# A change to a kernel

A Trainium2 kernel in raw Bass. Each change is traced through the code before it is run; then its result is given, and at the end why.

## The inputs

From the reference program:

~~~python
kernel_name = 'mk_conv_attn_hybrid_d4_conv_nchw512_r4_70652c'
~~~

The reference program's inputs, by name, type and shape:

~~~text
x: float32 [16, 128, 28, 28]
L0_conv_first_factor: float32 [32, 128]
L0_conv_core_tensor: float32 [32, 32, 3, 3]
L0_conv_last_factor: float32 [128, 32]
L0_conv_bias: float32 [128]
L1_conv_w_sieve1: float32 [128, 128]
L1_conv_w_sieve2: float32 [128, 128]
L1_conv_w_source: float32 [128, 128]
L1_conv_w_lin: float32 [128, 128]
L2_attn_Wq: float32 [128, 128]
L2_attn_Wk: float32 [128, 128]
L2_attn_Wv: float32 [128, 128]
L2_attn_Wo: float32 [128, 128]
L2_ffn_Ws: float32 [128, 8]
L2_ffn_bs: float32 [8]
L2_ffn_W1: float32 [8, 128, 512]
L2_ffn_b1: float32 [8, 512]
L2_ffn_W2: float32 [8, 512, 128]
L2_ffn_b2: float32 [8, 128]
L3_attn_w_qkv: float32 [128, 384]
L3_attn_b_qkv: float32 [384]
L3_attn_w_out: float32 [128, 128]
L3_attn_b_out: float32 [128]
L3_ffn_gate_weight: float32 [16, 128]
L3_ffn_w1: float32 [16, 512, 128]
L3_ffn_w2: float32 [16, 128, 512]
~~~

## The kernel

This version passes the check below. Parts that the changes do not touch are left out, as marked.

~~~python
import numpy as np
import concourse.bass as bass
from concourse import mybir
from contextlib import ExitStack
fp32 = mybir.dt.float32
bf16 = mybir.dt.bfloat16
i32 = mybir.dt.int32
ALU = mybir.AluOpType
ACT = mybir.ActivationFunctionType
AX = mybir.AxisListType
P = 128
B = 16
HW = 28
S = HW * HW
# ... lines 15 to 18 left out
class Chain:
    def __init__(self, eng, sem, first, per_turn):
        self.eng, self.sem, self.first, self.per_turn, self.n = eng, sem, first, per_turn, 0
# ... lines 22 to 25 left out
    def done(self):
        assert self.n == self.per_turn, (self.n, self.per_turn)
class Mem:
    def __init__(self, nc, stack, stage):
        self.nc, self.stack, self.stage, self.sems = nc, stack, stage, []
        stack.callback(self.clear)
    def sb(self, name, shape, dt=fp32):
        return self.stack.enter_context(self.nc.sbuf_tensor(f"{self.stage}_{name}", shape, dt))
    def ps(self, name, shape, dt=fp32):
        return self.stack.enter_context(self.nc.psum_tensor(f"{self.stage}_{name}", shape, dt))
    def sem(self, name):
        self.sems.append(self.nc.alloc_semaphore(f"{self.stage}_{name}"))
        return self.sems[-1]
# ... lines 39 to 42 left out
def conv_stage(nc, a, R):
# ... lines 44 to 46 left out
    with ExitStack() as stack:
        m = Mem(nc, stack, "conv")
        ft3 = m.sb("ft3", [P, KW, RQ])
        core = m.sb("core", [RQ, KW, KW * RQ])
# ... lines 51 to 61 left out
        both = range(2)
# ... lines 63 to 98 left out
        s_ch = [m.sem(f"chain{y}") for y in both]
# ... lines 100 to 119 left out
        with nc.Block() as block:
# ... lines 121 to 184 left out
            def _(dve):
# ... lines 186 to 195 left out
                LINKS = (5, 7)
# ... lines 197 to 258 left out
MROWS = 3
PIECES = 3
Q_SLOTS = (0, 0, 1, 1, 0, 2)
K_SLOTS = (0, 1, 0, 1, 2, 0)
D_HEADS, D_DIM = 16, 8
V16 = 4 * (P + D_DIM)
SEG = 256
# ... lines 266 to 277 left out
def attn_inputs(nc, a, R, qd, kd, vd, names, dilated):
    heads, dim = (D_HEADS, D_DIM) if dilated else (A_HEADS, A_DIM)
    chunks = D_CHUNKS if dilated else [(c * P, P) for c in range(S // P)]
    with ExitStack() as stack:
# ... lines 282 to 309 left out
        s_xc = m.sem("centred_ready")
# ... lines 311 to 338 left out
        with nc.Block() as block:
# ... lines 340 to 391 left out
            def _(pe):
# ... lines 393 to 398 left out
                def norm_steps(n, first):
                    if not first:
                        pe.wait_ge(s_xcc, n)
                    product(center, R[:, n, :], pc).then_inc(s_xc, 1)
# ... lines 403 to 470 left out
            def _(dve):
# ... lines 472 to 479 left out
                def norm_xc(n, first=False):
                    dve.wait_ge(s_xc, n + 1)
# ... lines 482 to 531 left out
class Turn:
    def __init__(self, e, lo=None, half=None):
        self.e, self.lo, self.half = e, e if lo is None else lo, e // 2 if half is None else half
# ... lines 535 to 537 left out
    def plus(self, n):
        return Turn(self.e + n, self.lo + n, self.half + (self.lo + n) // 2 - self.lo // 2)
    @property
    def side(self):
        return self.lo % 2
    def wait(self, eng, sem, f):
# ... lines 544 to 562 stand in the diff
        for x in self.of.get(t.lo, self.of["mid"]):
            if x[0] in self.rotate:
                out.append((x, self.base(t.lo, t.e) + n, (self.base(t.lo, t.lo) + n) % 2, self.base(t.lo, t.lo) + n))
                n += 1
            else:
                out.append((x, None, None, None))
        return out
    def run(self, eng, do, peel=1, lead=0):
        last = self.images - 1
        first = 1 + 2 * lead
        for e in range(-1, first):
            do(Turn(e))
        pairs = (last - 1) // 2 - (peel - 1) - lead
        with eng.Fori(0, pairs) as i:
            for c in (first, first + 1):
                do(Turn.looped(i, c))
        for e in range(first + 2 * pairs, self.images + 1):
            do(Turn(e))
# ... lines 581 to 583 left out
NCH = S // TOK
FF = 512
class Experts:
    def __init__(self, experts, picks):
        self.n, self.picks = experts, picks
        least = T * picks // TILE
        self.tiles = (least + experts - 1 + 1) // 2 * 2
        self.spare = self.tiles - least
        self.rows = self.n * REGION + self.spare * TILE
GELU = Experts(8, 1)
SILU = Experts(16, 2)
NEWTON = 3
class Links(Chain):
    def link(self, ins):
        self.n += 1
        ins.then_inc(self.sem, 1)
    def ready(self):
        if self.n:
            self.eng.wait_ge(self.sem, self.first + self.n)
class Router:
    def __init__(self, nc, m, a, R, ex, weight, bias, xs, keep, ident=None):
        self.nc, self.a, self.R, self.ex, self.xs = nc, a, R, ex, xs
        self.weight, self.bias = weight, bias
        E, K = ex.n, ex.picks
        self.place, self.region = keep["place"], keep["region"]
        self.posa, self.gates, self.gates_t = keep.get("posa"), keep.get("gates"), keep.get("gates_t")
# ... lines 610 to 613 left out
        self.before = m.sb("r_before", [TOK, P], bf16)
# ... lines 615 to 643 left out
        self.den = m.sb("r_den", [TOK, NCH])
        if K == 2:
            self.w1 = m.sb("r_w1", [TOK, NCH])
            self.w2 = m.sb("r_w2", [TOK, NCH])
            self.s_gd = m.sem("r_gates_stored")
            self.gate = m.sb("r_gate", [TOK, NCH, E])
# ... lines 650 to 656 left out
        self.s_xc = m.sem("r_rows_centred")
        self.s_sq = m.sem("r_squares_ready")
        self.s_rs = m.sem("r_rstd_ready")
        self.s_xt = m.sem("r_rows_ready")
        self.s_oh = m.sem("r_picks_ready")
        self.s_df = m.sem("r_differences_ready")
        self.s_dfe = m.sem("r_difference_exps_ready")
# ... lines 664 to 677 stand in the diff
        return t[0:TOK, :].rearrange("k (o e) -> k o e", o=1).broadcast_to([TOK, NCH, self.ex.n])
    def sp_setup(self, sp):
        E = self.ex.n
        loads = [(self.center[:], self.a["center"]), (self.w[:], self.a[self.weight]), (self.xc[:, 0, :], self.a["before"]),
                 (self.rev[:], self.a[f"rev{E}"]), (self.place[0][:], self.a[f"region{E}"])]
        if self.ex.picks == 1:
            loads.append((self.lbias[:], self.a[self.bias].broadcast_to([P, E])))
        for dst, src in loads:
            sp.dma_start(dst, src).then_inc(self.s_w, 16)
# ... lines 687 to 693 stand in the diff
        if im.lo == 0:
            pe.wait_ge(self.s_w, self.WEIGHTS)
            nc.tensor.matmul(rot[:, 0, 0:E], self.center[:], self.w[:], start=True, stop=True).then_inc(self.s_wp, 1)
            pe.wait_ge(self.s_wc, 1)
# ... lines 698 to 705 left out
        self.nc.vector.memset(self.ones[:], 1.0)
        self.nc.vector.tensor_copy(self.before[:], self.xc[:, 0, :]).then_inc(self.s_set, 1)
    def dve_router(self, dve, im, rot):
# ... lines 709 to 720 stand in the diff
    def pool_square(self, pool, im):
        pool.wait_ge(self.s_xc, im.e + 1)
        if im.lo >= 2:
            pool.wait_ge(self.s_sct[im.side], self.SCT * im.half)
        self.nc.gpsimd.tensor_tensor(self.xt[im.side][:], self.xc[:], self.xc[:], ALU.mult).then_inc(self.s_sq, 1)
    def pool_norm(self, pool, im):
# ... lines 727 to 735 stand in the diff
        ch.link(nc.vector.tensor_reduce(self.total[:], self.xt[im.side][:], AX.X, ALU.add))
        yield
        ch.ready()
# ... lines 739 to 774 left out
        if K == 1:
            nc.vector.tensor_copy(self.ohb[:], oh[:, 0]).then_inc(self.s_oh, 1)
            nc.vector.tensor_tensor(self.df[:], lg[:], self.over(self.top[:, 0, :]), ALU.subtract).then_inc(self.s_df, 1)
# ... lines 778 to 784 stand in the diff
        yield
    def dve_rsqrt(self, dve, ch):
        nc, y = self.nc, self.root
# ... lines 788 to 794 left out
        for n in range(NEWTON):
# ... lines 796 to 803 left out
            if n < NEWTON - 1:
# ... lines 805 to 821 left out
    def dve_ranks(self, dve, im, rot):
        nc, E = self.nc, self.ex.n
        nc.vector.tensor_tensor(self.slot[:], rot[0:TOK, 0, 0:NCH * E].rearrange("k (c e) -> k c e", e=E), self.each(self.place[im.side]), ALU.add)
        return nc.vector.tensor_tensor(self.place[1 - im.side][:], rot[:, 1, 0:E], self.place[im.side][:], ALU.add)
    def dve_positions(self, dve, im, ch):
        nc, K = self.nc, self.ex.picks
# ... lines 828 to 844 left out
    def dve_gates(self, dve, im, ch):
        nc = self.nc
        dve.wait_ge(self.s_dfe, im.e + 1)
        if self.ex.picks == 1:
            ch.ready()
            ch.link(nc.vector.tensor_reduce(self.den[:], self.dfe[:], AX.X, ALU.add))
            yield
            ch.ready()
            ch.link(nc.vector.reciprocal(self.gates[:, im.e, :], self.den[:]))
            return
        ch.ready()
        ch.link(nc.vector.tensor_scalar(self.den[:], self.dfe[:, :, 0], 1.0, None, ALU.add))
        yield
        ch.ready()
        ch.link(nc.vector.reciprocal(self.w1[:], self.den[:]))
# ... lines 860 to 870 left out
        nc.vector.tensor_tensor(self.gate[:], self.eq[:], self.sc[:], ALU.add).then_inc(self.s_gate, 1)
    def pe_gate(self, pe, im, rot):
        pe.wait_ge(self.s_gate, im.e + 1)
        for c in range(NCH):
            ins = self.nc.tensor.transpose(rot[0:self.ex.n, c // 4, c % 4 * TOK:(c % 4 + 1) * TOK], self.gate[:, c, :], self.ident[0:TOK, 0:TOK])
        return ins
    def dve_gate(self, dve, im, rot):
# ... lines 878 to 883 stand in the diff
        sp.dma_start(dst, self.image[0:self.ex.n, :]).then_inc(self.s_gd, 16)
    def sp_done(self, sp):
        sp.wait_ge(self.s_gd, 16 * B)
# ... lines 887 to 900 left out
def route_tail(nc, a, ex, xs, table, keep, stage, early, s_early, positions=None, counts=None):
    E, K, NT = ex.n, ex.picks, ex.tiles
    ROWS = ex.tiles // 2 if ex.tiles > P else ex.tiles
    GR = ex.tiles // ROWS
    place, posa = keep["place"][B % 2], keep.get("posa")
    with ExitStack() as stack:
# ... lines 907 to 923 left out
        both = m.sb("both", [P, 2, GR])
# ... lines 925 to 932 left out
        s_ch = m.sem("chain")
# ... lines 934 to 938 left out
        with nc.Block() as block:
# ... lines 940 to 967 left out
            def _(dve):
                nc.vector.memset(zrow[:], 0.0).then_inc(s_set, 1)
                dve.wait_ge(s_w, 16 * 4)
                ch = Chain(dve, s_ch, 0, 11 + (0 if K == 2 else 3 + 2 * (E - 1)))
                wide = lambda t: t[:, :].rearrange("o (u e) -> o u e", u=1).broadcast_to([P, GR, E])
                nc.vector.tensor_copy(fill[:], place[0:1, :]).then_inc(s_fill, 1)
                ch.link(nc.vector.tensor_tensor(tl[:], place[:], region[:], ALU.subtract))
# ... lines 975 to 1002 left out
def attention(nc, a, R, qd, kd, vd):
    HEADS4 = 4
    FULL = S // P
    LEFT = S - 32
    UI = 4 * (FULL * HEADS4 + 1)
# ... lines 1008 to 1024 left out
    def steps(finish, exps, maxima):
        out = []
        def score(n):
            if exps:
                out.append(("score", n))
            for x in range(BUN):
                at = weigh_after(x)
                if (exps and at == n) or (finish and at - UI == n):
                    out.append(("weigh", x))
            for ph in range(4):
                at = PH * (ph + 1) + 6
                if (exps and at == n) or (finish and at - UI == n):
                    out.append(("take", ph))
        for k in range(NMX):
            score(2 * k)
            if maxima:
                out.append(("max", k))
            score(2 * k + 1)
            if maxima and k == 31:
                out.append(("turn", 0))
            if exps and k == 6:
                out.append(("turn", 1))
            if finish:
                out += {5: [("compact",)], 9: [("den",)], 13: [("add",)]}.get(k, [])
            if exps and k == NMX // 2 + 2:
                out.append(("load", 0))
        if exps:
            out.append(("load", 1))
        return out
    pipe = Pipeline(steps, ("max", "turn", "compact", "den", "add"), B)
    def image_of(t, x):
        late = (x[0] == "weigh" and weigh_after(x[1]) >= UI) or x == ("take", 3) or x[0] in ("compact", "den", "add")
        return t.plus(-1) if late else t
    with ExitStack() as stack:
# ... lines 1059 to 1067 left out
        pick = m.sb("pick", [P, 16], bf16)
# ... lines 1069 to 1075 left out
        e_ = m.sb("exps", [P, NP, HS])
# ... lines 1077 to 1089 left out
        rot = [m.ps(f"rot{b}", [P, 2, BANK]) for b in two]
# ... lines 1091 to 1096 left out
        s_free = m.sem("rot_free")
# ... lines 1098 to 1104 left out
        s_ch = m.sem("max_chain")
# ... lines 1106 to 1112 left out
        with nc.Block() as block:
            @block.sync
            def _(sp):
# ... lines 1116 to 1129 left out
                def do(t):
# ... lines 1131 to 1133 left out
                    for (x, pos, b, lo) in pipe.turn(t):
                        if x == ("load", 0) and t.lo < B - 1:
                            t.wait(sp, s_o, lambda e: 4 * e)
                            load_v(nxt)
                        if x[0] == "turn":
                            g = x[1]
                            img = nxt if g == 0 else t
                            sp.wait_ge(s_free, pos + 1)
# ... lines 1142 to 1150 left out
            def _(pool):
# ... lines 1152 to 1155 left out
                def do(t):
                    for (x, pos, b, lo) in pipe.turn(t):
                        im = image_of(t, x)
                        if x[0] == "max" and x[1] in (GM - 1, NMX - 1):
                            g = x[1] // GM
                            pool.wait_ge(s_free, pos + 1)
# ... lines 1162 to 1170 left out
                        if x == ("take", 3):
                            pool.wait_ge(s_o, 4 * im.e + 4)
                            im.wait(pool, s_oc, lambda e: e)
# ... lines 1174 to 1179 left out
            def _(pe):
                def do(t):
                    nxt = t.plus(1)
                    for (x, pos, b, lo) in pipe.turn(t):
                        im = image_of(t, x)
                        if lo is not None and lo >= 2:
                            pe.wait_ge(s_free, pos - 1)
                        if x[0] == "score":
# ... lines 1188 to 1193 left out
                            t.wait(pe, s_ex, lambda e: UI * e + bank_left_by(t.side, n) + 1)
# ... lines 1195 to 1217 left out
                        if x[0] == "turn":
# ... lines 1219 to 1222 left out
                            rows = rot[b][0:MROWS * 4, 0, 0:FULL * P // 2].bitcast(bf16)
                            for c in range(FULL):
                                nc.tensor.transpose(rows[:, c * P:(c + 1) * P], mp[g][:, c, :, :].rearrange("k p h -> k (p h)"), ident[:])
                            nc.tensor.matmul(rot[b][0:MROWS * 4, 1, 0:16], mp[g][:, FULL, :, :].rearrange("k p h -> k (p h)"), pick[:], start=True, stop=True).then_inc(s_fill, 1)
                        if x[0] == "weigh":
# ... lines 1228 to 1232 left out
                            if c == 0:
                                t.wait(pe, s_o, lambda e: 4 * e + n // BPH)
# ... lines 1235 to 1246 left out
                        if x[0] == "den":
                            pe.wait_ge(s_free, pos_rec + 1)
# ... lines 1249 to 1252 left out
                        if x[0] == "add":
                            pe.wait_ge(s_free, pos_on + 1)
# ... lines 1255 to 1259 left out
            def _(act):
                def do(t):
                    for (x, pos, b, lo) in pipe.turn(t):
                        im = image_of(t, x)
                        if x[0] == "score":
                            n = x[1]
                            last = (n - NP) // PH * BPH + (n - NP) % PH // HEADS4
                            if (n - NP) % PH % HEADS4 == 0:
                                t.wait(act, s_av, lambda e: BUN * e + last + 1)
                            act.wait_ge(s_sc, UI * t.e + n + 1)
                            nc.scalar.activation(e_[:, n % NP, :], sbank[(n + t.side) % 3][:, 0:HS], ACT.Exp, scale=A_DIM ** -0.5).then_inc(s_ex, 1)
                        if x[0] == "take":
                            ph = x[1]
                            act.wait_ge(s_av, BUN * im.e + BPH * (ph + 1))
                            if ph == 0:
                                im.wait(act, s_oc, lambda e: e)
# ... lines 1276 to 1285 left out
            def _(dve):
# ... lines 1287 to 1290 left out
                def do(t):
                    nxt, prv = t.plus(1), t.plus(-1)
                    for (x, pos, b, lo) in pipe.turn(t):
                        if x == ("turn", 0):
                            nxt.wait(dve, s_mr[0], lambda e: 16 * MROWS * e)
                        if x == ("turn", 1):
                            t.wait(dve, s_mr[1], lambda e: 16 * MROWS * e)
                        if lo is not None:
                            dve.wait_ge(s_fill, pos + 1)
                        if x[0] == "max":
                            g, i = divmod(x[1], GM)
                            into = mx[:, g, i // HEADS4, i % HEADS4:i % HEADS4 + 1] if i < GM - 1 else mxl[:, g:g + 1]
                            nc.vector.tensor_reduce(into, rot[b][:, :, 0:HS], AX.XY, ALU.max).then_inc(s_free, 1)
                        if x[0] == "turn":
                            nc.vector.tensor_copy(mt[x[1]][:, 0:FULL * P], rot[b][0:MROWS * 4, 0, 0:FULL * P // 2].bitcast(bf16))
                            nc.vector.tensor_copy(mt[x[1]][:, FULL * P:S], rot[b][0:MROWS * 4, 1, 0:16]).then_inc(s_free, 1)
                        if x[0] == "compact":
                            nc.vector.reciprocal(rec[:], rot[b][:, 0, 0:BLK]).then_inc(s_free, 1)
                        if x[0] == "den":
                            dve.wait_ge(s_oc, prv.e + 1)
                            nc.vector.tensor_tensor(halves(on[:]), rot[b][:, :, 0:HS], halves(o_both[:]), ALU.mult).then_inc(s_free, 1)
                        if x[0] == "add":
                            r = halves(R[:, prv.e, :])
                            nc.vector.tensor_tensor(r, rot[b][:, :, 0:HS], r, ALU.add).then_inc(s_free, 1)
                pipe.run(dve, do)
OWN = 2 * SEG + 16
def dilated_inputs(nc, a, R, qd, kd, vd):
    with ExitStack() as stack:
# ... lines 1319 to 1340 left out
        s_xc = m.sem("centred_ready")
# ... lines 1342 to 1367 left out
        with nc.Block() as block:
# ... lines 1369 to 1404 left out
            def _(pe):
# ... lines 1406 to 1416 left out
                def norm_steps(n, first):
                    if not first:
                        pe.wait_ge(s_xcc, n)
                    centre(R[:, n, :], pc).then_inc(s_xc, 1)
# ... lines 1421 to 1478 left out
            def _(dve):
# ... lines 1480 to 1483 left out
                def norm_xc(n, first=False):
                    dve.wait_ge(s_xc, n + 1)
# ... lines 1486 to 1524 left out
                project(B - 1, PAIRS - 1, 1, True)
D_UN = 32
D_KR = QROWS + MROWS
# ... lines 1528 to 1538 stand in the diff
                out.append(("score", n))
            for gr in range(GROUPS):
                if (exps and 8 * gr + 10 == n) or (finish and 8 * gr + 10 - D_UN == n):
                    out.append(("weigh", gr))
                if (exps and 8 * gr + 13 == n) or (finish and 8 * gr + 13 - D_UN == n):
                    out.append(("take", gr))
        for h in range(D_HEADS):
            score(2 * h)
            if maxima:
                out.append(("max", h))
            score(2 * h + 1)
            if maxima and h == 9:
                out.append(("turn", 0))
            if exps and h == 2:
# ... lines 1553 to 1579 stand in the diff
        m = Mem(nc, stack, "dil")
        two = range(2)
        wo = m.sb("wo", [P, 3, P])
        b_out = m.sb("b_out", [P, 1])
# ... lines 1584 to 1595 left out
        v = [m.sb(f"v{s}", [P, 4, D_HEADS * (D_DIM + 1)]) for s in two]
        v16 = [m.sb(f"v16_{s}", [P, V16]) for s in two]
        e_ = m.sb("exps", [P, NP, BANK])
        e16 = m.sb("exps16", [P, 256])
        sm = m.sb("masked_scores", [16, 256])
        mx = m.sb("mx", [P, D_HEADS, 4])
        mx16 = m.sb("mx16", [16, D_HEADS])
        neg_rest = m.sb("neg_rest", [P, 2, 4, 8])
        neg16 = m.sb("neg16", [16, 2, D_HEADS])
# ... lines 1605 to 1618 left out
        rot = [m.ps(f"rot{b}", [P, 2, BANK]) for b in two]
# ... lines 1620 to 1628 left out
        s_free = m.sem("rot_free")
# ... lines 1630 to 1640 left out
        s_ch = m.sem("max_chain")
        LOADS = 16 * 2 * len(Q_SLOTS)
        router = Router(nc, m, a, R, SILU, "L3_router", None, xs, keep, ident32)
        WEIGHTS = 16 * 9
        with nc.Block() as block:
            @block.sync
            def _(sp):
# ... lines 1648 to 1665 left out
                router.sp_setup(sp)
                def do(t):
                    nxt = t.plus(1)
                    if t.lo < 0:
                        load_v(nxt)
                    for (x, pos, b, lo) in pipe.turn(t):
                        if x == ("load", 0) and t.lo < B - 1:
                            t.wait(sp, s_o, lambda e: 4 * e)
# ... lines 1674 to 1682 stand in the diff
                            sp.wait_ge(s_free, pos + 1)
                            for r in range(MROWS):
                                sp.dma_start(q[img.side][g][QROWS + r:QROWS + r + 1, :, :], mt[g][8 * r:8 * r + 8, :]).then_inc(s_mr[g], 16)
                        if x[0] == "load" and t.lo < B - 2:
# ... lines 1687 to 1689 left out
                            load(t.plus(2), g)
                pipe.run(sp, do, peel=2, lead=1)
                router.sp_done(sp)
            @block.gpsimd
            def _(pool):
# ... lines 1695 to 1699 left out
                router.pool_setup(pool)
                pool.wait_ge(s_zp, 1)
                pool.wait_ge(s_w, WEIGHTS)
                def do(t):
                    n = 6 * (t.e + 1)
                    for (x, pos, b, lo) in pipe.turn(t):
                        im = image_of(t, x)
                        def split(c, src, rest, piece, zero_):
                            ch = Chain(pool, s_ch, 9 * (t.e + 1) + 3 * c, 3)
# ... lines 1709 to 1711 left out
                            ch.done()
                            nc.gpsimd.tensor_tensor(piece(1), rest(1), zero_, ALU.add).then_inc(s_mp, 1)
                            pool.wait_ge(s_mp, n + 2 * c + 1)
                            nc.gpsimd.tensor_tensor(piece(2), rest(1), piece(1), ALU.subtract).then_inc(s_mp, 1)
                        if x[0] == "max" and x[1] in (7, 15):
                            g = x[1] // 8
                            pool.wait_ge(s_free, pos + 1)
# ... lines 1719 to 1727 stand in the diff
                            split(0, mx16[:, :].rearrange("k (g h) -> k g h", g=2), lambda r: neg16[:, r, :].rearrange("k (g h) -> k g h", g=2), lambda p: mp16[0:16, :, p, :], zero[0:16, 0:2, :])
                        if x[0] == "take":
                            gr = x[1]
                            pool.wait_ge(s_o, 4 * im.e + gr + 1)
                            if gr == 0:
                                im.wait(pool, s_oc, lambda e: 3 * e)
# ... lines 1734 to 1740 left out
                pipe.run(pool, do, lead=1)
                router.pool_done(pool)
            @block.tensor
            def _(pe):
                def do(t):
                    nxt = t.plus(1)
                    for (x, pos, b, lo) in pipe.turn(t):
                        im = image_of(t, x)
                        if lo is not None and lo >= 2:
                            pe.wait_ge(s_free, pos - 1)
                        if x[0] == "score":
# ... lines 1752 to 1758 left out
                            t.wait(pe, s_ex, lambda e: D_UN * e + bank_left_by(k) + 1)
# ... lines 1760 to 1774 left out
                        if x[0] == "max16":
                            pe.wait_ge(s_ld[nxt.side][1], LOADS * (nxt.half + 1))
                            for h in range(D_HEADS):
# ... lines 1778 to 1780 left out
                        if x[0] == "turn":
# ... lines 1782 to 1785 left out
                            rows = rot[b][0:MROWS * 8, 0, 0:SEG].bitcast(bf16)
                            for c in range(4):
                                nc.tensor.transpose(rows[:, c * P:(c + 1) * P], mp[g][:, c, :, :].rearrange("k p h -> k (p h)"), ident[:])
                            nc.tensor.transpose(rot[b][0:MROWS * 8, 1, 0:P // 2].bitcast(bf16), mp16[:, g, :, :].rearrange("k p h -> k (p h)"), ident[:]).then_inc(s_fill, 1)
                        if x[0] == "weigh":
# ... lines 1791 to 1794 left out
                            im.wait(pe, s_o, lambda e: 4 * e + gr)
# ... lines 1796 to 1802 left out
                        if x[0] == "compact":
# ... lines 1804 to 1808 left out
                            pos_rec = pos
                        if x[0] == "den":
                            pe.wait_ge(s_free, pos_rec + 1)
# ... lines 1812 to 1814 left out
                            pos_on = pos
                        if x[0] == "score16":
# ... lines 1817 to 1831 left out
                        if x[0] == "rows":
                            router.pe_rows(pe, im, rot[b]).then_inc(s_fill, 1)
                        if x[0] == "ranks":
                            router.pe_ranks(pe, im, rot[b]).then_inc(s_fill, 1)
                        if x[0] == "gate":
                            router.pe_gate(pe, im, rot[b]).then_inc(s_fill, 1)
                        if x[0] == "add":
                            pe.wait_ge(s_free, pos_on + 1)
# ... lines 1840 to 1844 left out
                pipe.run(pe, do, lead=1)
            @block.scalar
            def _(act):
                def do(t):
                    pos16 = None
                    for (x, pos, b, lo) in pipe.turn(t):
                        im = image_of(t, x)
                        if x[0] == "score":
                            k = x[1]
                            if k % 8 == 0:
                                t.wait(act, s_av, lambda e: 4 * e + k // 8 - 1)
                            act.wait_ge(s_sc, D_UN * t.e + k + 1)
                            nc.scalar.activation(e_[:, k % NP, :], sbank[k % 3][:], ACT.Exp, scale=D_DIM ** -0.5).then_inc(s_ex, 1)
                        if x[0] == "soft":
                            router.act_soft(act, im)
                        if x[0] == "score16":
                            pos16 = pos
                        if x[0] == "exp16":
                            act.wait_ge(s_free, pos16 + 1)
                            t.wait(act, s_on16, lambda e: e)
                            nc.scalar.activation(e16[0:16, :], sm[:], ACT.Exp, scale=D_DIM ** -0.5).then_inc(s_e16, 1)
                        if x[0] == "take":
                            gr = x[1]
                            act.wait_ge(s_av, 4 * im.e + gr + 1)
                            if gr == 0:
                                im.wait(act, s_oc, lambda e: 3 * e)
# ... lines 1871 to 1877 left out
                pipe.run(act, do, lead=1)
            @block.vector
            def _(dve):
# ... lines 1881 to 1890 left out
                router.dve_setup(dve)
                def do(t):
                    nxt, prv = t.plus(1), t.plus(-1)
                    for (x, pos, b, lo) in pipe.turn(t):
                        if x[0] == "rows":
                            router.dve_router(dve, prv, rot[b])
                        if lo is not None:
                            if x[0] == "turn":
                                (nxt if x[1] == 0 else t).wait(dve, s_mr[x[1]], lambda e: 16 * MROWS * e)
                            dve.wait_ge(s_fill, pos + 1)
                        if x[0] == "max":
                            nc.vector.tensor_reduce(mx[:, x[1], :], rot[b][:, :, :].rearrange("k s (q n) -> k (s q) n", n=SEG), AX.X, ALU.max).then_inc(s_free, 1)
                        if x[0] == "max16":
                            t.wait(dve, s_e16, lambda e: e)
                            nc.vector.tensor_tensor(sm[:], rot[b][0:16, 0, 0:256], mask_max[:], ALU.add).then_inc(s_free, 1)
                            dve.wait_ge(s_free, pos + 1)
                            nc.vector.tensor_reduce(mx16[:], sm[:, :].rearrange("k (h n) -> k h n", n=16), AX.X, ALU.max).then_inc(s_mx16, 1)
                        if x[0] == "turn":
                            nc.vector.tensor_copy(mt[x[1]][:, 0:2 * SEG], rot[b][0:MROWS * 8, 0, 0:SEG].bitcast(bf16))
                            nc.vector.tensor_copy(mt[x[1]][:, 2 * SEG:OWN], rot[b][0:MROWS * 8, 1, 0:8].bitcast(bf16)).then_inc(s_free, 1)
                        if x[0] == "compact":
                            nc.vector.reciprocal(rec[:], rot[b][:, 0, 0:P]).then_inc(s_free, 1)
                        if x[0] == "den":
                            dve.wait_ge(s_oc, 3 * prv.e + 3)
                            nc.vector.tensor_tensor(on[:], rot[b][:, 0, :], o_sum[0][:], ALU.mult).then_inc(s_free, 1)
                        if x[0] == "score16":
                            nc.vector.tensor_tensor(sm[:], rot[b][0:16, 0, 0:256], mask_exp[:], ALU.add).then_inc(s_free, 1)
                        if x[0] == "weigh16":
# ... lines 1919 to 1921 left out
                            ch.done()
                            nc.vector.tensor_tensor(on16[:], rot[b][:, 0, 0:16], rec16[:], ALU.mult).then_inc(s_free, 1)
                            dve.wait_ge(s_free, pos + 1)
                            dve.sem_inc(s_on16, 1)
                        if x[0] == "add":
                            y = rot[b][:, :, :].rearrange("p c n -> p (c n)")
                            router.dve_stored(dve, prv)
                            for dst, src in checkerboard(R[:, prv.e, :], y):
                                ins = nc.vector.scalar_tensor_tensor(dst, src, b_out[:], dst, ALU.add, ALU.add)
# ... lines 1931 to 1948 stand in the diff
    with ExitStack() as stack:
        m = Mem(nc, stack, stage)
        two = range(2)
# ... lines 1952 to 1954 left out
        router = m.sb("router", [P, E])
        ident = m.sb("ident", [P, P])
        before32 = m.sb("before32", [TOK, P])
        before = m.sb("before", [TOK, P], bf16)
        ones = m.sb("ones", [TOK, P], bf16)
        rev = m.sb("rev", [P, E])
        place = m.sb("place", [P, E])
# ... lines 1962 to 1983 left out
        den = m.sb("den", [TOK, NCH])
# ... lines 1985 to 1988 left out
        gate = [m.sb(f"gate{j}", [TOK, NCH, E]) for j in two]
        slot = m.sb("slot", [TOK, NCH, E])
        pick = m.sb("pick", [TOK, NCH, E])
# ... lines 1992 to 2017 left out
        pk = m.ps("ranks", [P, BANK])
        s_w = m.sem("weights")
        s_xc = m.sem("centred_ready")
# ... lines 2021 to 2043 left out
        s_ch = m.sem("chain")
# ... lines 2045 to 2055 left out
        with nc.Block() as block:
# ... lines 2057 to 2098 left out
            def _(pe):
# ... lines 2100 to 2105 left out
                def norm_steps(n, first):
                    if not first:
                        pe.wait_ge(s_xcc, n)
                    product(center, R[:, n, :], pc).then_inc(s_xc, 1)
# ... lines 2110 to 2120 left out
                def assign(img, j, steps_):
# ... lines 2122 to 2159 left out
            def _(act):
# ... lines 2161 to 2168 left out
                def assign(img, j, norm_next):
# ... lines 2170 to 2185 left out
            def _(dve):
# ... lines 2187 to 2194 left out
                LINKS = 5 + 2 + 4 + 1 if K == 1 else 5 + 1 + 5 + 5 + 6 + 1
                def over(t):
                    return t.rearrange("k (c o) -> k c o", o=1).broadcast_to([TOK, NCH, E])
                def norm_xc(n, first=False):
                    dve.wait_ge(s_xc, n + 1)
# ... lines 2200 to 2208 left out
                def assign(img, j, last):
# ... lines 2210 to 2251 left out
                    def gate_tokens():
# ... lines 2253 to 2256 left out
                        else:
# ... lines 2258 to 2262 left out
                            nc.vector.tensor_tensor(gate[j][:], ga[:], gb[:], ALU.add).then_inc(s_gate, 1)
# ... lines 2264 to 2310 left out
class Tile:
    def __init__(self, c, i=None):
        self.lo = c if i is None else c + UNROLL
        self.t = c if i is None else UNROLL * i + c
        self.fours = c // 4 if i is None else UNROLL // 4 * i + c // 4
        self.stored = self.lo // 2 - 1 if i is None else UNROLL // 2 * i + c // 2 - 1
# ... lines 2317 to 2338 left out
def experts_gelu(nc, a, xs, ys, table, w1, w2, s_early):
# ... lines 2340 to 2342 left out
    with ExitStack() as stack:
# ... lines 2344 to 2360 left out
        py = [m.ps(f"py{n}", [P, BANK]) for n in two]
# ... lines 2362 to 2365 left out
        s_ch = m.sem("chain")
# ... lines 2367 to 2376 left out
        with nc.Block() as block:
# ... lines 2378 to 2396 left out
            def _(pe):
                pe.wait_ge(s_w, 16)
                pe.wait_ge(s_early, 16 * 2 * E)
                pe.wait_ge(s_b, 16 * 2 * PIECES)
# ... lines 2401 to 2543 left out
def experts_silu(nc, a, xs, table, counts, ymean, w1, s_early, gates_d, gates_t, s_gates):
# ... lines 2545 to 2547 left out
    with ExitStack() as stack:
# ... lines 2549 to 2553 left out
        only = m.sb("only", [P, E, E])
# ... lines 2555 to 2579 left out
        s_ch = m.sem("chain")
# ... lines 2581 to 2673 left out
def finish(nc, R, gates_t, ymean, out):
# ... lines 2675 to 2711 left out
def routed_gelu(nc, a, R):
    xs = nc.dram_tensor("gelu_rows", (GELU.rows, P), fp32, kind="Internal").ap()
# ... lines 2714 to 2724 left out
        route(nc, a, R, GELU, dict(w="L2_router", b="L2_router_b"), xs, table, "r1", early, s_early, positions=positions, gates=gates)
        experts_gelu(nc, a, xs, ys, table, w1, w2, s_early)
        combine(nc, a, R, ys, positions, gates)
def dilated_and_routed(nc, a, R, out):
    xs = nc.dram_tensor("silu_rows", (SILU.rows, P), fp32, kind="Internal").ap()
# ... lines 2730 to 2745 left out
def program(nc, a, out):
    with ExitStack() as stack:
        m = Mem(nc, stack, "main")
        R = m.sb("resid", [P, B, S])
# ... lines 2750 to 2753 left out
        attn_inputs(nc, a, R, qd, kd, (v1,), dict(w=["L2_wq", "L2_wk", "L2_wv"]), False)
# ... lines 2755 to 2757 left out
def layouts(v):
# ... lines 2759 to 2819 left out
    for ex in (GELU, SILU):
# ... lines 2821 to 2825 left out
        rows = ex.tiles // 2 if ex.tiles > P else ex.tiles
# ... lines 2827 to 2839 left out
~~~

## The check

Each version is built for the chip and then run in the instruction-level simulator with its race detector on. The run must end, and the outputs must be finite and agree with the reference within bounds. A version can fail by a data race, a semaphore race, a deadlock, NaN or inf, wrong values, a read of memory that it has not written, or a refusal by the build. The simulator fills memory that was never written with NaN and refuses most reads of bytes that still belong to an earlier tile.

## Change 1, to the kernel above

~~~diff
--- before.py
+++ after.py
@@ -544,19 +544,24 @@
         if f(self.lo) > 0:
             eng.wait_ge(sem, f(self.e))
 class Pipeline:
-    def __init__(self, steps, rotate, images):
+    def __init__(self, steps, rotate, images, older=False):
         self.images = images
         self.steps, self.rotate = steps, rotate
-        self.of = {-1: steps(False, False, True), 0: steps(False, True, True), "mid": steps(True, True, True),
-                   images - 1: steps(True, True, False), images: steps(True, False, False)}
+        if older:
+            self.of = {-1: steps(False, False, True, False), 0: steps(False, True, True, False), 1: steps(True, True, True, False),
+                       "mid": steps(True, True, True, True), images - 1: steps(True, True, False, True), images: steps(True, False, False, True)}
+        else:
+            self.of = {-1: steps(False, False, True), 0: steps(False, True, True), "mid": steps(True, True, True),
+                       images - 1: steps(True, True, False), images: steps(True, False, False)}
         count = lambda s: sum(x[0] in rotate for x in s)
         self.first = [0, count(self.of[-1])]
         self.first.append(self.first[1] + count(self.of[0]))
+        self.first.append(self.first[2] + count(self.of.get(1, self.of["mid"])))
         self.per_turn = count(self.of["mid"])
     def base(self, lo, e):
-        if lo <= 0:
+        if lo <= 1:
             return self.first[lo + 1]
-        return self.first[2] + self.per_turn * (e - 1) if lo < self.images else self.base(1, e - 1) + sum(
+        return self.first[3] + self.per_turn * (e - 2) if lo < self.images else self.base(2, e - 1) + sum(
             x[0] in self.rotate for x in self.of[self.images - 1])
     def turn(self, t):
         out, n = [], 0
@@ -664,14 +669,17 @@
         self.s_pos = m.sem("r_positions_ready")
         self.s_gate = m.sem("r_gates_ready")
         self.s_hold = m.sem("r_held")
-        self.s_ch = m.sem("r_chain")
+        self.s_ch = m.sem("r_picks_chain")
+        self.s_cs = m.sem("r_places_chain")
         self.s_sct = [m.sem(f"r_rows_scattered{j}") for j in two]
         self.SCT = 16 * NCH * K
         self.SCATTERS = NCH * K
         self.WEIGHTS = 16 * (6 if K == 1 else 5)
-        self.LINKS = (13 if K == 1 else 23) + 1 + 3 * NEWTON
         self.ROOT = 2 + 2 + 3 * NEWTON
-        self.PIECES = (self.ROOT + (8 if K == 1 else 13), self.ROOT + (13 if K == 1 else 24))
+        self.PICKS = self.ROOT + (8 if K == 1 else 13)
+        self.PLACES = 5 if K == 1 else 11
+        self.PICK_LINKS = self.PICKS - 2
+        self.PLACE_LINKS = 4 if K == 1 else 9
     def over(self, t):
         return t.rearrange("k (c o) -> k c o", o=1).broadcast_to([TOK, NCH, self.ex.n])
     def each(self, t):
@@ -687,7 +695,6 @@
     def sp_fetch(self, sp, im, s_free, pos):
         src = self.R[:, bass.ds(im.e, 1), :].rearrange("p b s -> p (b s)")
         sp.wait_ge(s_free, pos + 1)
-        im.wait(sp, self.s_xc, lambda e: e)
         sp.dma_start(self.image[:], src).then_inc(self.s_im, 16)
     def pe_rows(self, pe, im, rot):
         nc, E = self.nc, self.ex.n
@@ -709,12 +716,10 @@
         if im.lo == 0:
             dve.wait_ge(self.s_wp, 1)
             self.nc.vector.tensor_copy(self.wc[:], rot[:, 0, 0:self.ex.n]).then_inc(self.s_wc, 1)
-    def dve_stored(self, dve, im):
-        if im.lo > 0:
-            dve.wait_ge(self.s_gd, 16 * im.e)
     def dve_rows(self, dve, im, rot):
         nc, E = self.nc, self.ex.n
         im.wait(dve, self.s_xt, lambda e: e)
+        im.wait(dve, self.s_cs, lambda e: self.PLACE_LINKS * e)
         nc.vector.tensor_copy(self.xc[:, 0:4, :], rot[0:TOK, 0, :].rearrange("k (c d) -> k c d", c=4))
         nc.vector.tensor_copy(self.xc[:, 4:NCH, :], rot[0:TOK, 1, 0:3 * P].rearrange("k (c d) -> k c d", c=3)).then_inc(self.s_xc, 1)
         return nc.vector.tensor_copy(self.raw[:], rot[0:TOK, 1, 3 * P:3 * P + NCH * E].rearrange("k (c e) -> k c e", e=E))
@@ -727,9 +732,9 @@
         pool.wait_ge(self.s_rs, im.e + 1)
         wide = self.rstd[:, :].rearrange("k (c o) -> k c o", o=1).broadcast_to([TOK, NCH, P])
         self.nc.gpsimd.tensor_tensor(self.xt[im.side][:], self.xc[:], wide, ALU.mult).then_inc(self.s_xt, 1)
-    def dve_assign(self, dve, im):
+    def dve_picks(self, dve, im):
         nc, E, K = self.nc, self.ex.n, self.ex.picks
-        ch = Links(dve, self.s_ch, self.LINKS * im.e, self.LINKS)
+        ch = Links(dve, self.s_ch, self.PICK_LINKS * im.e, self.PICK_LINKS)
         lg, oh = self.lg, self.oh
         dve.wait_ge(self.s_sq, im.e + 1)
         ch.ready()
@@ -778,7 +783,10 @@
         else:
             nc.vector.tensor_tensor(self.ohb[:], oh[:, 0], oh[:, 1], ALU.add).then_inc(self.s_oh, 1)
             nc.vector.tensor_tensor(self.df[:, :, 0], self.top[:, 1, :], self.top[:, 0, :], ALU.subtract).then_inc(self.s_df, 1)
+        ch.done()
         yield
+    def dve_places(self, dve, im):
+        ch = Links(dve, self.s_cs, self.PLACE_LINKS * im.e, self.PLACE_LINKS)
         yield from self.dve_positions(dve, im, ch)
         yield from self.dve_gates(dve, im, ch)
         ch.done()
@@ -878,6 +886,9 @@
         for b, cs in ((0, 4), (1, 3)):
             ins = self.nc.vector.tensor_copy(self.image[0:self.ex.n, 4 * TOK * b:4 * TOK * b + cs * TOK], rot[0:self.ex.n, b, 0:cs * TOK])
         return ins
+    def dve_stored(self, dve, im):
+        if im.lo > 0:
+            dve.wait_ge(self.s_gd, 16 * im.e)
     def sp_gate(self, sp, im, s_free, pos):
         dst = self.gates_t[:, bass.ds(im.e, 1), :].rearrange("e b s -> e (b s)")
         sp.wait_ge(s_free, pos + 1)
@@ -1528,11 +1539,16 @@
 def dilated_attention(nc, a, R, qd, kd, vd, xs, keep):
     NP = 16
     GROUPS = 4
-    def assign_at(n):
-        return 11 + n // 13 if n < 26 else 14 if n < 31 else 15
-    def scatter_at(n):
-        return 15 + (n + 1) // 2 if n < 3 else 14 + n
-    def steps(finish, exps, maxima):
+    def route_steps(h, lag):
+        out = []
+        if h == 1:
+            out += [("ranks", lag), ("soft", lag)] + [("place", n, lag) for n in range(5)]
+        if h >= 2:
+            out.append(("scatter", h - 2, lag))
+        if h == 2:
+            out += [("place", n, lag) for n in range(5, 11)]
+        return out + {4: [("gate", lag)], 5: [("store", lag)]}.get(h, [])
+    def steps(finish, exps, maxima, older):
         out = []
         def score(n):
             if exps:
@@ -1553,27 +1569,24 @@
                 out.append(("turn", 1))
             if maxima and h == 3:
                 out.append(("max16",))
+            if older:
+                out += route_steps(h, 2)
             if finish:
-                out += {4: [("compact",)], 6: [("den",)], 8: [("add",)], 10: [("rows",)], 13: [("ranks",)]}.get(h, [])
-                for n in range(37):
-                    if assign_at(n) == h:
-                        out.append(("assign", n))
-                out += {14: [("soft",)], 15: [("gate",)]}.get(h, [])
-                for n in range(2 * NCH):
-                    if scatter_at(n) - D_HEADS == h:
-                        out.append(("scatter", n, 2))
-                for n in range(2 * NCH):
-                    if scatter_at(n) == h or h == D_HEADS - 1 and not exps and scatter_at(n) >= D_HEADS:
-                        out.append(("scatter", n, 1))
+                out += {4: [("compact",)], 6: [("den",)], 9: [("add",)], 10: [("fetch",)], 12: [("rows",)]}.get(h, [])
+                out += [("pick", n) for n in range(26) if 12 + n // 7 == h]
+            if older and not exps and h == D_HEADS - 1:
+                for n in range(D_HEADS):
+                    out += route_steps(n, 1)
             if exps:
                 out += {7: [("score16",)], 9: [("load", 0)], 11: [("weigh16",)], 15: [("load", 1)]}.get(h, [])
                 if h == 9:
                     out.append(("exp16",))
         return out
-    pipe = Pipeline(steps, ("max", "max16", "turn", "compact", "den", "score16", "weigh16", "add", "rows", "ranks", "gate"), B)
+    pipe = Pipeline(steps, ("max", "max16", "turn", "compact", "den", "score16", "weigh16", "add", "rows", "ranks", "gate"), B, True)
+    ROUTE_STEPS = ("ranks", "soft", "place", "gate", "store", "scatter")
     def image_of(t, x):
-        late = (x[0] in ("weigh", "take") and x[1] == 3) or x[0] in ("compact", "den", "add", "rows", "assign", "ranks", "soft", "gate")
-        return t.plus(-x[2] if x[0] == "scatter" else -1 if late else 0)
+        late = (x[0] in ("weigh", "take") and x[1] == 3) or x[0] in ("compact", "den", "add", "fetch", "rows", "pick")
+        return t.plus(-x[-1] if x[0] in ROUTE_STEPS else -1 if late else 0)
     def bank_left_by(n):
         return n - 3 if n >= 3 else next(x for x in (-1, -2, -3) if (D_UN + x) % 3 == n)
     with ExitStack() as stack:
@@ -1674,9 +1687,13 @@
                             t.wait(sp, s_on16, lambda e: e)
                             load_v(nxt)
                         if x[0] == "add":
-                            router.sp_fetch(sp, image_of(t, x), s_free, pos)
+                            pos_add = pos
                         if x[0] == "gate":
-                            router.sp_gate(sp, image_of(t, x), s_free, pos)
+                            pos_gate = pos
+                        if x[0] == "fetch":
+                            router.sp_fetch(sp, image_of(t, x), s_free, pos_add)
+                        if x[0] == "store":
+                            router.sp_gate(sp, image_of(t, x), s_free, pos_gate)
                         if x[0] == "turn":
                             g = x[1]
                             img = nxt if g == 0 else t
@@ -1719,9 +1736,9 @@
                             split(1 + g, mx[:, 8 * g:8 * g + 8, :].rearrange("k h c -> k c h"), lambda r: neg_rest[:, r], lambda p: mp[g][:, :, p, :], zero[:])
                         if x[0] == "rows":
                             router.pool_square(pool, im)
-                        if x == ("assign", router.ROOT):
+                        if x == ("pick", router.ROOT):
                             router.pool_norm(pool, im)
-                        if x[0] == "scatter" and im.lo >= 0:
+                        if x[0] == "scatter":
                             router.pool_scatter(pool, im, x[1])
                         if x[0] == "max16":
                             pool.wait_ge(s_mx16, t.e + 2)
@@ -1931,18 +1948,20 @@
                             ins.then_inc(s_free, 1)
                         if x[0] == "rows":
                             router.dve_rows(dve, prv, rot[b]).then_inc(s_free, 1)
-                            pos_rows, picks = pos, router.dve_assign(dve, prv)
-                        if x[0] == "ranks":
-                            router.dve_ranks(dve, prv, rot[b]).then_inc(s_free, 1)
-                            pos_ranks = pos
-                        if x[0] == "assign":
+                            pos_rows, picks = pos, router.dve_picks(dve, prv)
+                        if x[0] == "pick":
                             if x[1] == router.ROOT:
                                 dve.wait_ge(s_free, pos_rows + 1)
-                            if x[1] == router.PIECES[0]:
+                            next(picks)
+                        if x[0] == "ranks":
+                            router.dve_ranks(dve, image_of(t, x), rot[b]).then_inc(s_free, 1)
+                            pos_ranks, places = pos, router.dve_places(dve, image_of(t, x))
+                        if x[0] == "place":
+                            if x[1] == 0:
                                 dve.wait_ge(s_free, pos_ranks + 1)
-                            next(picks)
+                            next(places)
                         if x[0] == "gate":
-                            router.dve_gate(dve, prv, rot[b]).then_inc(s_free, 1)
+                            router.dve_gate(dve, image_of(t, x), rot[b]).then_inc(s_free, 1)
                 pipe.run(dve, do, lead=1)
 def route(nc, a, R, ex, names, xs, table, stage, early, s_early, positions=None, gates=None, counts=None, gates_t=None):
     E, K = ex.n, ex.picks
~~~

### Trace

1. The diff, in order.
 - `Pipeline.__init__`: new `older` flag, step list for turn 1, one more entry in `first`.
 - `base`: `lo <= 1` now returns `self.first[lo + 1]`; later turns count from `first[3]` with `e - 2`.
 - Router semaphores: `s_ch` kept for picks, `s_cs` new for places; LINKS is split into PICK_LINKS and PLACE_LINKS.
 - `sp_fetch`: loses its `s_xc` wait.
 - `dve_stored`: moved only. `dve_rows`: gains a `s_cs` wait.
 - `dve_assign`: split into `dve_picks` and `dve_places`.
 - `dilated_attention`: ranks, soft, place, gate, store and scatter lag by two turns, with new step lists; fetch and store become their own steps.
 - sync, gpsimd and vector code: dispatch the new steps.

2. Link counts for SILU (K = 2). ROOT = 2 + 2 + 9 = 13 and PICKS = 26. Old LINKS = 23 + 1 + 9 = 33; now 24 + 9 = 33. Old pieces ran to 37; now 26 + 11 = 37. `range(26)` with `12 + n // 7` gives 7, 7, 7 and 5 picks at h = 12 to 15. Places 0 to 4 fall at h = 1 and 5 to 10 at h = 2. The `yield` after `ch.done()` supplies the last stop of each generator. The position body is left out, but the totals agree.

3. Does the places chain lose order, since `ready()` waits for nothing at n = 0? Place 0 follows `dve.wait_ge(s_free, pos_ranks + 1)`, which covers `slot`. `ohb` reached TensorE through `s_oh`, and the ranks fill came back through `s_fill`; `oh` was finished before `ohb` was formed. Closed by that chain.

4. Can the next picks overwrite what places still read? At turn 5, `dve_rows` for image 4 waits `s_cs >= 9 * 4 = 36`. Images 0 to 3 have then finished their places, image 3 at h = 1 and 2 of this same turn. `df` was read before `dfe`, for which `dve_gates` waits on `s_dfe`. The unlinked `gate` write increments `s_gate`, which the gate transposes consume before `s_fill` returns. No overlap.

5. Who protects `image` now that `im.wait(sp, self.s_xc, ...)` is gone? Fetch waits on `s_free` of the add. VectorE reaches the add of turn t only after rows of turn t - 1, for which it waited on `s_fill`, so TensorE's reads are finished. The add also passes `dve_stored`: at turn 5, image 4, `s_gd >= 64`, which is images 0 to 3. Image 3's store is issued at h = 5 and the add comes at h = 9. At turn 16 the value is 240, images 0 to 14, with image 14 stored at h = 5. The store's DMA has completed before fetch writes, and SP issues it first, so there is no deadlock.

6. Scatter and `xt`. At turn 5 scatters 0 to 13 of image 3 run at h = 2 to 15, and the square of image 4 writes the other side. Its wait, `SCT * half`, needs image 2, issued in turn 4. Scatter 0 is listed before places 5 to 10, but it is on another engine and places do not wait for it. At turn 16, h = 15, picks 21 to 25 precede the lag-1 steps of image 15. The position buffers' own guards are left out; the printed order of square, picks and positions is kept.

7. Turn table of the dilated pipe. Runs there use `lead=1`, so `first = 1 + 2 = 3` and turns -1 to 2 are unrolled. Turn 1 takes `of[1]`, which holds no older steps, so no image -1 arises. Turn 2 starts at `first[3]`, and turn 3 at `first[3] + per_turn`. Turn 16 is `base(2, 15)` plus the count of turn 15. These agree.

8. `Pipeline` is also used by `attention`, without `older`: `pipe = Pipeline(steps, ("max", "turn", "compact", "den", "add"), B)`, and its VectorE run is `pipe.run(dve, do)`, so lead = 0. Then `first = 1`, and the body of `eng.Fori(0, pairs)` is traced with `Turn.looped(i, 1)` and `Turn.looped(i, 2)`. pairs = 7, so these stand for turns 1, 3, 5, ..., 13 and 2, 4, ..., 14. Is `base` still a function of the loop index for the first of them?

9. Before, lo = 1 gave `self.first[2] + self.per_turn * (e - 1)`, with e carrying the loop variable. After, `if lo <= 1: return self.first[lo + 1]` gives the plain number `first[2]` and drops e. The lines defining `looped` are left out. `lo` serves as the numeric stand-in for e: `base(t.lo, t.lo)`, `side`, and `f(self.lo) > 0`, which asks whether the smallest value needs a wait. For a loop from 0 that smallest value is c = 1. `pool_square`'s `im.lo >= 2` is consistent with this, since looped turn 3 there handles image 2. Were lo instead c + 2 = 3, the expression would be `first[3] + per_turn * (e - 2)`, which is right; the printed lines do not fully exclude it.

10. With lo = 1, counts in attention: there are NMX maxima and two turns, plus compact, den and add, per middle turn. At i = 0 (turn 1), `pos = first[2] + n`, correct. At i = 1 (turn 3), the right value is `first[2] + 2 * per_turn + n`, yet the wait still uses `first[2] + n`. `dve.wait_ge(s_fill, pos + 1)` is already met from turn 1, so VectorE may run `tensor_reduce(into, rot[b][:, :, 0:HS], ...)` while TensorE fills that bank. `pe.wait_ge(s_free, pos - 1)` is equally met, so TensorE may write `rot[b]` before VectorE has read it. No other printed wait joins the two for a max step.

11. What that means on the chip: the engines have separate queues. The Trainium skill's PSUM page says two engines on one bank and quadrant at once are not arbitrated, raise an error and return wrong data. A stale greater-or-equal wait cannot hang; it lets accesses through unordered. The race detector would meet this at turn 3 of `attention`, which comes before the dilated stage, and ahead of any comparison of outputs.

12. Weighing. The reorganised routing holds up: `image`, `oh`, `slot`, `xt` and the link counts all close. The exposed place is the shared `base`, whose widened `lo <= 1` case freezes the wait values of odd looped turns in the undelayed attention pipe. It depends on an unprinted `looped`, for which lo = c is the natural reading. The forecast is an unordered PSUM access between TensorE and VectorE, with a pass remaining possible if looped turns carry a larger lo.

Verdict before the run: it fails with a data race (chance of passing: 33 in 100).

### Result

The version failed with a data race.

~~~text
PsumBankConflict: PSUM bank conflict (core 0): PE WRITE(attn_rot1) and the earlier DVE READ(attn_rot1) both use PSUM bank 6, partitions 0-31, and nothing orders them: the earlier instruction is DVE instruction #871 and engine PE is only synchronized with DVE instructions through #870.
Prior Instruction I-6604 : DVE TensorReduce wait:S[attn_rot_filled]>=R[DVE_tmp_6601] out=[dt.float32@attn_mx_set+51:[[56, 128], [1, 1]]] in=[dt.float32@attn_rot1_set:[[1024, 128], [512, 2], [1, 392]]] op=AluOpType.max axis=AxisListType.XY  update:S[attn_rot_free]++1
Current Instruction I-2437 :  PE Matmult wait:S[attn_qk_loaded00]>=R[PE_tmp_2434] out=[dt.float32@attn_rot1_set:[[1024, 128], [1, 392]]] in=[dt.bfloat16@attn_k00_set:[[3136, 96], [1, 392]], dt.bfloat16@attn_q00_set:[[3136, 96], [1, 128]]] start_tensor_calc=True stop_tensor_calc=True tile_size=(128, 128) tile_position=(0, 0) 
~~~

## Trying a fix

Steps 9 and 10 found this: the PE write to `attn_rot1`, bank 6, is held by a frozen `s_free` wait, leaving DVE's `TensorReduce` #871 uncovered beyond #870. `base` must keep `e` for `lo == 1`; mending it there cures every engine's waits.

~~~diff
--- before.py
+++ after.py
@@ -560,6 +560,8 @@
         self.per_turn = count(self.of["mid"])
     def base(self, lo, e):
-        if lo <= 1:
+        if lo <= 0:
             return self.first[lo + 1]
+        if lo == 1:
+            return self.first[2] + self.per_turn * (e - 1)
         return self.first[3] + self.per_turn * (e - 2) if lo < self.images else self.base(2, e - 1) + sum(
             x[0] in self.rotate for x in self.of[self.images - 1])
~~~

In `attention`, turn 1 has the middle step list, so `first[2] + per_turn * (e - 1)` is exact for every odd looped turn. In the dilated pipe `lead=1` keeps turn 1 unrolled, where `e - 1` is 0 and the shorter list is still counted properly. Turn 2 onward is untouched. The remaining risk is the dilated stage, which the first fault hid: its two-turn lag rests on guards in left-out router lines. A pass is more likely than not. Chance of passing: 77 in 100.

The patched version passed the check.

The run confirms that the frozen count was the fault and that the dilated stage, which the race had hidden, also passes in the simulator; the patched version was not run on a chip. The patch cures the fault: `base` again counts with `e` at `lo == 1`, so the release waits have their right values and no order is added beyond them. It gives up no part of the change.

## Why change 1 failed

The rule is the code's own two-buffer release count: a fill of `rot[b]` may start only once the use two positions earlier has been released. On a semaphore that only rises from turn to turn, as `s_free` does here, a wait for at least a count gives that order only if the count moves with the turn. Before the change, `lo == 1` took the expression with `per_turn * (e - 1)`, which did.

On a chip the exposure is real: the Trainium skill's PSUM page says that an overlap in one bank and quadrant raises an error and corrupts reads. Scores not yet read could also be overwritten.

The trace in hindsight. The forecast was right. Steps 8 to 10 decided it, and they hold: `lead=0`, the loop body standing for turns 1, 3, ..., 13, and the frozen `first[2]`. Step 10 named both directions; the message shows the second, a TensorE write that nothing orders after VectorE's earlier read.

Step 9 rested on the left-out `looped`, reading lo as c; the result bears that reading out, since with lo = 3 the wait would have been right. Steps 2 and 6 rested partly on left-out position code; the patched version, which keeps the router changes, supports their closings in the simulator only.

To carry over. When a special case in a shared position formula is widened, check every pipeline that uses it with its own `lead`: a case reached inside a runtime loop must keep the loop variable, or its semaphore waits freeze at the first trip's value.
